# A change to a kernel

A Trainium2 kernel in raw Bass for eight cores. Each change is traced through the code before it is run; then its result is given, and at the end why.

## The inputs

From the reference program:

~~~python
kernel_name = 'mk_adaln_d1_jaxref_1024_f83685'
def setup_inputs(seed: int = 0):
    np.random.seed(seed)
    _w = jnp.asarray
    def _L0_attn_setup():
        import jax, jax.numpy as jnp
        import numpy as np
        B, S, D_IN = (4, 2048, 1024)
        D_Q = D_K = D_V = 1024
        key = jax.random.key(seed)
        ks = jax.random.split(key, 6)
        s = lambda d: 1.0 / np.sqrt(d)
        return {'x': jax.random.normal(ks[0], (B, S, D_IN), dtype=jnp.float32), 'Wk': jax.random.normal(ks[1], (D_K, D_IN), dtype=jnp.float32) * s(D_IN), 'Wq': jax.random.normal(ks[2], (D_Q, D_IN), dtype=jnp.float32) * s(D_IN), 'Wv': jax.random.normal(ks[3], (D_V, D_IN), dtype=jnp.float32) * s(D_IN), 'Wa': jax.random.normal(ks[4], (D_Q, D_K), dtype=jnp.float32) * s(D_K), 'Wb': jax.random.normal(ks[5], (D_V, D_V), dtype=jnp.float32) * s(D_V)}
    _L0_attn_in = _L0_attn_setup()
    def _L0_ffn_setup():
        import jax, jax.numpy as jnp
        import numpy as np
        BITS = 8
        LORA_RANK = 16
        LORA_ALPHA = 32
        SCALING = LORA_ALPHA / LORA_RANK
        def fake_quant_weight(w, bits=BITS):
            qmax = 2.0 ** (bits - 1) - 1
            scale = jnp.max(jnp.abs(w)) / qmax
            wq = jnp.clip(jnp.round(w / scale), -qmax - 1, qmax) * scale
            return w + jax.lax.stop_gradient(wq - w)
        def qat_lora_linear(x, W, b, A, B):
            Wq = fake_quant_weight(W)
            base = jnp.einsum('bsi,oi->bso', x, Wq) + b
            lora = jnp.einsum('bsr,or->bso', jnp.einsum('bsi,ri->bsr', x, A), B)
            return base + SCALING * lora
        key = jax.random.key(seed)
        ks = jax.random.split(key, 9)
        d, f = (1024, 4096)
        s_in = 1.0 / np.sqrt(d)
        s_ff = 1.0 / np.sqrt(f)
        return {'hidden_states': jax.random.normal(ks[0], (4, 2048, d), jnp.float32), 'W_fc': jax.random.normal(ks[1], (f, d), jnp.float32) * s_in, 'b_fc': jnp.zeros((f,), jnp.float32), 'A_fc': jax.random.normal(ks[2], (LORA_RANK, d), jnp.float32) * s_in, 'B_fc': jnp.zeros((f, LORA_RANK), jnp.float32), 'W_proj': jax.random.normal(ks[3], (d, f), jnp.float32) * s_ff, 'b_proj': jnp.zeros((d,), jnp.float32), 'A_proj': jax.random.normal(ks[4], (LORA_RANK, f), jnp.float32) * s_ff, 'B_proj': jnp.zeros((d, LORA_RANK), jnp.float32)}
    _L0_ffn_in = _L0_ffn_setup()
    _L0_c = _w((lambda *s: np.random.randn(*s).astype(np.float32) * 0.05)(4, 1024))
    _L0_wmod = _w((lambda *s: np.random.randn(*s).astype(np.float32) * 0.05)(1024, 6 * 1024) * (1024 ** -0.5))
    _d = {
        "L0_attn_x": _L0_attn_in["x"],
        "L0_attn_Wk": _L0_attn_in["Wk"],
        "L0_attn_Wq": _L0_attn_in["Wq"],
        "L0_attn_Wv": _L0_attn_in["Wv"],
        "L0_attn_Wa": _L0_attn_in["Wa"],
        "L0_attn_Wb": _L0_attn_in["Wb"],
        "L0_ffn_W_fc": _L0_ffn_in["W_fc"],
        "L0_ffn_b_fc": _L0_ffn_in["b_fc"],
        "L0_ffn_A_fc": _L0_ffn_in["A_fc"],
        "L0_ffn_B_fc": _L0_ffn_in["B_fc"],
        "L0_ffn_W_proj": _L0_ffn_in["W_proj"],
        "L0_ffn_b_proj": _L0_ffn_in["b_proj"],
        "L0_ffn_A_proj": _L0_ffn_in["A_proj"],
        "L0_ffn_B_proj": _L0_ffn_in["B_proj"],
        "L0_c": _L0_c,
        "L0_wmod": _L0_wmod,
    }
    _x0 = _d["L0_attn_x"]
    _d["L0_attn_x"] = jax.random.normal(jax.random.fold_in(jax.random.key(seed), 1), (4, 4096, 1024), dtype=_x0.dtype)
    del _x0
    return _d
~~~

## The kernel

This version passes the check below. Parts that the changes do not touch are left out, as marked.

~~~python
import numpy as np
import ml_dtypes
import concourse.bass as bass
import concourse.mybir as mybir
from concourse.bass_utils import run_bass_kernel_spmd
from concourse.alu_op_type import AluOpType as OP
from contextlib import ExitStack
F32 = mybir.dt.float32
BF16 = mybir.dt.bfloat16
AF = mybir.ActivationFunctionType
AX = mybir.AxisListType
S, OWN, D, FF, R = 4096, 2048, 1024, 4096, 16
# ... lines 13 to 21 left out
QUANT_A = [0] * 10 + [2, 2, 2, 2, 2, 2]
QUANT_B = [0] * 9 + [6, 8, 8, 8, 8, 8, 6]
I_FIN = 9
NQO = 6
# ... lines 26 to 55 stand in the diff
    _stage("wv", _c, "wv", _c + 1, len(LOADS) % 4)
N_START = len(LOADS)
RING = (0, 1, 2, 3, 8, 9)
_n = {"wm": 24, "am": 0, "qz": 0}
def _fill(kind, count):
    for _ in range(count):
        k = _n[kind]
        sem = {"wm": "mac", "am": "amx", "qz": "qz2"}[kind]
        _stage(kind, k, sem, k + 1, RING[(len(LOADS) - N_START) % 6])
        _n[kind] = k + 1
N_IT = []
for _i in range(NQT):
    _fill("am", AMAX_A[_i])
    _fill("qz", QUANT_A[_i])
    if _i == I_FIN:
        for _k in range(4):
            _stage("lo", _k, "lora", _k + 1, RING[(len(LOADS) - N_START) % 6])
    if _i >= 2:
        _fill("wm", MACS[_i])
    _fill("am", AMAX_B[_i])
    _fill("qz", QUANT_B[_i])
    N_IT.append(len(LOADS))
PLACE = {what: n for n, what in enumerate(LOADS)}
BEFORE, USES = [], []
for _m in range(len(LOADS)):
    _same = [j for j in range(_m) if SLOT[j] == SLOT[_m]]
# ... lines 82 to 92 stand in the diff
    "gmx", "amx", "amr", "amst", "amg", "fin", "lora", "qz1", "qz2",
    "qf0", "qf1", "qf2", "qf3", "qf4", "qf5", "qp0", "qp1", "qp2", "qp3", "qp4", "qp5",
    "std2", "rs2", "wf0", "wf1", "wf2", "wf3", "wf4", "wf5", "wf6", "wf7",
    "wp0", "wp1", "wp2", "wp3", "gbl", "gbs", "fx0", "fx1", "fxn", "ftr", "fh2",
# ... lines 97 to 99 left out
def build():
# ... lines 101 to 129 left out
    KF = sb("KF", 32768, BF16)
    VT = sb("VT", 32768, BF16)
    R2 = sb("R2", 8192, BF16)
    R1 = sb("R1", 8192, BF16)
    R3 = sb("R3", 8192, BF16)
    ST = sb("ST", 4096)
    XR = sb("XR", 1024)
    MA = sb("MA", 2048)
    BC = sb("BC", 2304)
    QS = sb("QS", 2048, BF16)
    idb = sb("idb", 128, BF16)
    ones = sb("ones", 128)
    epsc = sb("epsc", 1)
# ... lines 143 to 155 left out
    lcol = sb("lcol", 16)
# ... lines 157 to 160 left out
    inv2 = sb("inv2", 2)
    qsc = sb("qsc", 2)
    def stg(n):
        t = SLOT[n]
# ... lines 165 to 176 stand in the diff
    amb = BC[:, 0:256]
    ah = BC[:, 1024:1536].bitcast(BF16)
    ahT = BC[:, 1536:2048].bitcast(BF16)
    qout = [MA[:, 0:512].bitcast(BF16), MA[:, 512:1024].bitcast(BF16)] + [
        R3[:, 4096 + j * 1024:4096 + (j + 1) * 1024] for j in range(4)]
    afc = BC[:, 0:512].bitcast(BF16)
    bfcB = BC[:, 512:1024].bitcast(BF16)
    apj = BC[:, 2048:2304].bitcast(BF16)
    bpjB = MA[:, 1024:1536].bitcast(BF16)
    l1 = MA[:, 1536:1792].bitcast(BF16)
    l2 = MA[:, 1792:2048].bitcast(BF16)
    hid_tiles = [R2, R1]
    gbs_bc, gbb_bc = ST[:, 2048:3072], ST[:, 3072:4096]
    res = [MA[:, 0:1024], XR[:]]
# ... lines 191 to 201 stand in the diff
        o = half * 16384 + ic * 2048 + t0
        return KF[:, o:o + n]
    def kf_tile(kt):
        half, t0 = kt // 16, (kt % 16) * 128
# ... lines 206 to 208 left out
    def bank(b):
        return PS[:, b * 512:(b + 1) * 512]
# ... lines 211 to 214 left out
    BO, BTA, BTB = 4, 6, 7
    COL_BANK = {0: 4, 1: 5, 3: 7, 4: 7}
    sm = {n: es.enter_context(nc.semaphore("s_" + n)) for n in SEMS}
    def st_wait(e, n):
        e.wait_ge(sm["st%d" % SLOT[n]], 16 * USES[n])
# ... lines 220 to 233 left out
    def src_of(kind, k):
        if kind == "wm":
# ... lines 236 to 244 left out
        w = {"wa": wa_in, "wq": wq_in, "wk": wk_in, "wb": wbT_in}[kind]
# ... lines 246 to 254 left out
    with nc.Block() as blk:
        @blk.sync
        def _(e):
            e.dma_start(out=ccol[:], in_=ccol_in).then_inc(sm["ld0"], 16)
            e.dma_start(out=idb[:], in_=idb_in).then_inc(sm["ld0"], 16)
            e.dma_start(out=bfc[:], in_=bfc_in).then_inc(sm["ld0"], 16)
# ... lines 261 to 283 stand in the diff
                while n < N_IT[i]:
                    load(n)
                    n += 1
            all_stored(e, range(32))
# ... lines 288 to 319 left out
            vt3 = VT[:].rearrange("p (h o) -> p h o", h=32)
# ... lines 321 to 339 left out
        def _(e):
            e.memset(ones[:], 1.0)
            e.memset(epsc[:], 1e-5).then_inc(sm["kset"], 1)
            def cast(kind, c, dst):
                n = PLACE[(kind, c)]
# ... lines 345 to 347 left out
            for c in range(8):
                cast("wq", c, wq_sb)
            for c in range(8):
                cast("wk", c, wk_sb)
# ... lines 352 to 359 stand in the diff
                e.wait_ge(sm["qz2"], k + 1)
                e.dma_start(out=w_dst(k), in_=qout[k % NQO]).then_inc(sm[qstore_sem(k)], 16)
            qk = 0
            for i in range(NQT + 2):
                t = i - 2
                if i == 5:
# ... lines 366 to 372 stand in the diff
                                ).then_inc(sm["xr"], 16)
                if i == I_FIN:
                    e.wait_ge(sm["amr"], 2)
                    e.dma_start(out=am_hbm, in_=amr[:]).then_inc(sm["amst"], 16)
# ... lines 377 to 380 left out
                if t >= 0:
                    e.wait_ge(sm["x1v"], 2 * (t + 1))
                    e.dma_start(out=x1_hbm[t * 128:(t + 1) * 128, :], in_=XR[:]
# ... lines 384 to 405 left out
        def _(e):
            def mac(k):
                n = PLACE[("wm", k)]
                seg, kc = k // 8, k % 8
                st_wait(e, n)
                if kc == 0:
                    if seg >= 2:
                        e.wait_ge(sm["mpe"], seg - 1)
                    if k == 0:
                        e.wait_ge(sm["silu"], 1)
                    e.tensor_scalar(out=acc[seg % 2], in0=stg(n), scalar1=scol[:, 0:1],
                                    scalar2=None, op0=OP.mult).then_inc(sm["mac"], 1)
                else:
                    e.wait_ge(sm["mac"], k)
                    e.scalar_tensor_tensor(out=acc[seg % 2], in0=stg(n),
                                           scalar=scol[:, kc:kc + 1], in1=acc[seg % 2],
                                           op0=OP.mult, op1=OP.add).then_inc(sm["mac"], 1)
            def col_evict(seg):
                e.wait_ge(sm["mpe"], seg + 1)
                e.tensor_scalar(out=cols[SEG[seg]][:], in0=bank(COL_BANK[seg])[:, 0:8],
                                scalar1=1.0 if SEG[seg] in ("ca", "cb") else 0.0,
                                scalar2=None, op0=OP.add).then_inc(sm["mev"], 1)
            def gate_evict(seg, nself):
                e.wait_ge(sm["mpe"], seg + 1)
                e.tensor_copy(out=ga_bc, in_=pO).then_inc(sm["gmx"], 1)
                e.wait_ge(sm["gmx"], 3 * nself - 2)
                e.scalar_tensor_tensor(out=acc[seg % 2], in0=ga_bc, scalar=-1.0, in1=ga_bc,
                                       op0=OP.mult, op1=OP.max).then_inc(sm["gmx"], 1)
                e.tensor_scalar(out=ga_bc, in0=ga_bc, scalar1=0.0, scalar2=2.0, op0=OP.is_ge,
                                op1=OP.mult)
                e.wait_ge(sm["gmx"], 3 * nself - 1)
                e.tensor_scalar(out=acc[seg % 2], in0=acc[seg % 2], scalar1=0.25, scalar2=None, op0=OP.max
                                ).then_inc(sm["gmx"], 1)
                e.wait_ge(sm["gmx"], 3 * nself)
                e.scalar_tensor_tensor(out=ga_bc, in0=ga_bc, scalar=-1.0, in1=acc[seg % 2],
                                       op0=OP.add, op1=OP.mult).then_inc(sm["mev"], 1)
            def ln_stats(k):
                n = PLACE[("x", k)]
# ... lines 444 to 450 left out
            def ln_apply(k):
                n = PLACE[("x", k)]
                e.wait_ge(sm["lstd"], k + 1)
                e.reciprocal(out=rstd1[:, k:k + 1], in_=std1[:, k:k + 1]).then_inc(sm["rstd"], 1)
                e.wait_ge(sm["rstd"], k + 1)
                if k % 2 == 1:
                    e.scalar_tensor_tensor(out=nmr1[:, k:k + 1], in0=mv[:, 2 * k:2 * k + 1],
# ... lines 458 to 463 stand in the diff
                                    scalar1=mv[:, 2 * k:2 * k + 1], scalar2=rstd1[:, k:k + 1],
                                    op0=OP.subtract, op1=OP.mult).then_inc(sm["xn"], 1)
            def own_block(b):
                e.wait_ge(sm["kfe"], 4 * (b + 1))
                if b == 0:
                    e.wait_ge(sm["mev"], 2)
                if b >= 2:
                    e.wait_ge(sm["qmm"], 8 * (b - 1))
                for ic in range(8):
                    i_ = e.tensor_scalar(out=R3[:, (b % 2) * 4096 + ic * 512:
                                                (b % 2) * 4096 + (ic + 1) * 512],
                                         in0=kf(0, ic, b * 512, 512),
                                         scalar1=cols["ca"][:, ic:ic + 1],
                                         scalar2=cols["sa"][:, ic:ic + 1],
                                         op0=OP.mult, op1=OP.add)
                i_.then_inc(sm["hown"], 1)
            for k in range(4):
                ln_stats(k)
                if k >= 1:
                    ln_apply(k - 1)
            for j in range(16):
                mac(j)
                if j % 4 == 3:
                    k = 4 + j // 4
                    ln_stats(k)
                    ln_apply(k - 1)
                if j == 13:
                    col_evict(0)
            ln_apply(7)
            col_evict(1)
            own_block(0)
            for k in range(8, 32):
# ... lines 496 to 503 stand in the diff
                st_wait(e, n)
                e.tensor_reduce(out=amt[:, k:k + 1], in_=stg(n), axis=AX.X, op=OP.max,
                                apply_absolute_value=True).then_inc(sm["amx"], 1)
            def quant1(k):
                n = PLACE[("qz", k)]
# ... lines 509 to 511 left out
            def scales():
                e.wait_ge(sm["amx"], 64)
                for m in range(2):
                    e.tensor_reduce(out=amr[:, m:m + 1], in_=amt[:, m * 32:(m + 1) * 32],
                                    axis=AX.X, op=OP.max).then_inc(sm["amr"], 1)
# ... lines 517 to 530 left out
            def lora_ops():
                e.memset(l1, 0.0)
                e.memset(l2, 0.0)
                for k, (dst, w, sc) in enumerate(((afc, 1024, None), (bfcB, 1024, inv2[:, 0:1]),
                                                  (apj, 512, None), (bpjB, 1024, inv2[:, 1:2]))):
                    n = PLACE[("lo", k)]
                    st_wait(e, n)
                    if sc is None:
                        e.tensor_copy(out=dst, in_=stg(n)[:, 0:w]).then_inc(sm["lora"], 1)
# ... lines 540 to 546 stand in the diff
                                         in0=bankT(BTB)[:, ic * 128:(ic + 1) * 128],
                                         scalar1=cols["ca"][:, ic:ic + 1],
# ... lines 549 to 554 stand in the diff
                    e.tensor_tensor(out=XR[:, vc * 512:(vc + 1) * 512], in0=bank(BO + vc),
                                    in1=XR[:, vc * 512:(vc + 1) * 512], op=OP.add
                                    ).then_inc(sm["x1v"], 1)
                e.wait_ge(sm["x1v"], 2 * t + 2)
                e.bn_stats(out=bst[:, 0:6], in_=XR[:, 0:512])
                e.bn_stats(out=bst[:, 6:12], in_=XR[:, 512:1024]).then_inc(sm["bns"], 1)
                e.wait_ge(sm["bns"], 33 + t)
                e.bn_aggr(out=mv2[:, 2 * t:2 * t + 2], in_=bst[:, 0:12]).then_inc(sm["ln2"], 1)
            def sums(t):
                c, m = (t % 2) * 8, (t % 2) * 8
                e.wait_ge(sm["expB"], t + 1)
                e.scalar_tensor_tensor(out=lcol[:, c + 2:c + 3], in0=lcol[:, c:c + 1],
                                       scalar=mcol[:, m + 4:m + 5], in1=lcol[:, c + 1:c + 2],
                                       op0=OP.mult, op1=OP.add).then_inc(sm["linv"], 1)
                e.wait_ge(sm["linv"], 2 * t + 1)
                e.reciprocal(out=lcol[:, c + 3:c + 4], in_=lcol[:, c + 2:c + 3]
# ... lines 571 to 573 left out
                e.tensor_copy(out=alphaT[:, g * 1024:(g + 1) * 1024], in_=bankT(BTA)
                              ).then_inc(sm["tAe"], 1)
            mk, ak, qk = 16, 0, 0
            for i in range(NQT):
# ... lines 578 to 597 stand in the diff
                if i == 1:
                    gate_evict(2, 1)
                if i == I_FIN:
                    scales2()
                    lora_ops()
                for _j in range(MACS[i]):
                    mac(mk)
# ... lines 605 to 623 left out
                if i == 1:
                    for g in range(16):
                        e.wait_ge(sm["vmm"], (g // 2) * 2 + 2)
                        if g == 0:
                            e.wait_ge(sm["mev"], 3)
                        o = g * 512
                        e.tensor_tensor(out=wvb[:, o:o + 512],
                                        in0=bank((6, 7, 4, 5)[g % 4]),
                                        in1=ga_bc[:, (g % 2) * 512:(g % 2 + 1) * 512], op=OP.mult
# ... lines 633 to 640 stand in the diff
                    e.wait_ge(sm["ftr"], kt - 1)
                e.tensor_scalar(out=QS[:, (kt % 2) * 1024:(kt % 2 + 1) * 1024],
                                in0=ST[:, (kt % 2) * 1024:(kt % 2 + 1) * 1024],
                                scalar1=mv2[:, 2 * kt:2 * kt + 1], scalar2=rstd2[:, kt:kt + 1],
                                op0=OP.subtract, op1=OP.mult).then_inc(sm["fxn"], 1)
            def ff_evict(kt):
# ... lines 647 to 650 left out
                for ic in range(8):
                    o = ic * 512 + tt * 128
                    i_ = e.tensor_scalar(out=h2(tb)[:, o:o + 128],
# ... lines 654 to 657 left out
                i_.then_inc(sm["fh2"], 1)
            def ff_l1(tb):
                e.wait_ge(sm["l1mm"], tb + 1)
                e.tensor_copy(out=l1, in_=bank(BTA)).then_inc(sm["l1e"], 1)
# ... lines 662 to 666 left out
            ff_norm(0)
            for kt in range(4):
                if kt + 1 < 4:
# ... lines 670 to 676 stand in the diff
            e.tensor_scalar(out=gbs_bc, in0=gbs_bc, scalar1=qsc[:, 1:2], scalar2=None,
                            op0=OP.mult).then_inc(sm["gbs"], 1)
            e.wait_ge(sm["std2"], 2)
# ... lines 680 to 682 left out
            for tb in range(4):
# ... lines 684 to 686 left out
                for j in range(4):
                    e.tensor_copy(out=l2[32 * j:32 * j + 16, :],
                                  in_=bank(0)[32 * j:32 * j + 16, :]).then_inc(sm["l2e"], 1)
                for tt in range(4):
# ... lines 691 to 693 left out
                    for vc in range(2):
# ... lines 695 to 697 left out
                        e.tensor_tensor(out=tmp, in0=bank(BO + vc),
# ... lines 699 to 710 left out
        def _(e):
            e.wait_ge(sm["ld0"], 48)
            e.activation(out=scol[:], in_=ccol[:], func=AF.Silu).then_inc(sm["silu"], 1)
            def cast(kind, c, dst):
                n = PLACE[(kind, c)]
                st_wait(e, n)
                e.activation(out=dst[:, c * 1024:(c + 1) * 1024], in_=stg(n), func=AF.Copy
                             ).then_inc(sm[kind], 1)
            def std_dev(k):
                e.wait_ge(sm["lnv"], k + 1)
                e.activation(out=std1[:, k:k + 1], in_=mv[:, 2 * k + 1:2 * k + 2], func=AF.Sqrt,
                             bias=epsc[:, 0:1]).then_inc(sm["lstd"], 1)
            def keys(k):
                e.wait_ge(sm["xtr"], k + 1)
                if k == 16:
                    e.wait_ge(sm["mmm"], 16)
                e.activation(out=kf_tile(k),
                             in_=bankT(BTA + k % 2).rearrange("p (i t) -> p i t", i=8),
                             func=AF.Copy).then_inc(sm["kfe"], 1)
            def ln_apply(k):
                n = PLACE[("x", k)]
                st_wait(e, n)
                e.wait_ge(sm["nmean"], k // 2 + 1)
                if k == 17:
                    e.wait_ge(sm["t2mm"], 16)
                e.activation(out=VT[:, k * 1024:(k + 1) * 1024], in_=stg(n), func=AF.Identity,
                             scale=rstd1[:, k:k + 1], bias=nmr1[:, k:k + 1]
                             ).then_inc(sm["xnp"], 1)
# ... lines 739 to 754 stand in the diff
                             ).then_inc(sm["t2a"], 1)
            def fold2(g):
                e.wait_ge(sm["mmm"], g + 1)
                e.activation(out=m_sb[:, g * 512:(g + 1) * 512], in_=bank(g % 6), func=AF.Copy
                             ).then_inc(sm["ma"], 1)
            for c in range(8):
                cast("wa", c, wa_sb)
            for g in range(16):
                fold1(g)
            e.wait_ge(sm["kset"], 1)
            std_dev(0)
            std_dev(1)
            for g in range(16):
                fold2(g)
                if g in (1, 3):
                    std_dev(2 + g // 2)
                    ln_apply(g)
                if g >= 8 and g % 2 == 0:
                    keys((g - 8) // 2)
                if g == 10 or g == 14:
                    std_dev(4 + (g - 10) // 4)
            ln_apply(5)
            keys(4)
            std_dev(6)
            keys(5)
            std_dev(7)
            ln_apply(7)
            keys(6)
            keys(7)
            std_dev(8)
# ... lines 785 to 802 stand in the diff
                e.activation(out=alphaT[:, o:o + 1024], in_=bankT(BTA), func=AF.Copy
                             ).then_inc(sm["tBe"], 1)
            def quant2(k):
# ... lines 806 to 808 left out
                if k == 0:
                    e.wait_ge(sm["mev"], 6)
                e.activation(out=qout[k % NQO], in_=stg(PLACE[("qz", k)]), func=AF.Copy,
                             bias=-MAGIC).then_inc(sm["qz2"], 1)
            def heads(i):
# ... lines 814 to 818 left out
                e.activation(out=ah, in_=pO, func=AF.Copy, scale=lcol[:, c + 3:c + 4]
                             ).then_inc(sm["ahv"], 1)
            qk = 0
            for i in range(NQT):
# ... lines 823 to 829 left out
                e.wait_ge(sm["mA"], i + 1)
                if i >= 1:
                    e.wait_ge(sm["trA"], 2 * i)
# ... lines 833 to 851 stand in the diff
            e.activation(out=std2[:, 0:14], in_=mv2[:, 1:28:2], func=AF.Sqrt,
                         bias=epsc[:, 0:1]).then_inc(sm["std2"], 1)
            evict_b(15, 0)
            evict_b(15, 1)
            heads(15)
            for tb in range(4):
                for oc in range(32):
                    e.wait_ge(sm["fc"], tb * 32 + oc + 1)
                    if tb == 0 and oc == 0:
                        e.wait_ge(sm["pv"], 16)
                    if tb == 0 and oc == 16:
                        e.wait_ge(sm["op"], 32)
                    if tb > 0 and oc == 0:
                        e.wait_ge(sm["pj"], 8 * tb)
                    e.activation(out=hid(oc), in_=bank(oc % 8), func=AF.Gelu,
                                 bias=bfc[:, oc:oc + 1], scale=qsc[:, 0:1]
                                 ).then_inc(sm["gelu"], 1)
                if tb == 0:
                    e.wait_ge(sm["ln2"], 16)
                    e.activation(out=std2[:, 14:16], in_=mv2[:, 29:32:2], func=AF.Sqrt,
                                 bias=epsc[:, 0:1]).then_inc(sm["std2"], 1)
        @blk.tensor
        def _(e):
            def mm(out, lhsT, rhs, k, n):
                return e.matmul(out=out, lhsT=lhsT, rhs=rhs, start=(k == 0), stop=(k == n - 1))
            def t2(g, c):
                kc, h = g // 2, g % 2
                return mm(bank(g % 8), wa_sb[:, c * 1024 + kc * 128:c * 1024 + (kc + 1) * 128],
                          wq_sb[:, c * 1024 + h * 512:c * 1024 + (h + 1) * 512], c, 8)
            for c in range(8):
                e.wait_ge(sm["wa"], c + 1)
                e.wait_ge(sm["wq"], c + 1)
                for g in range(8):
                    i_ = t2(g, c)
                    if c == 7:
                        i_.then_inc(sm["t2mm"], 1)
            for g in range(8, 16):
                e.wait_ge(sm["t2a"], g - 7)
                for c in range(8):
                    i_ = t2(g, c)
                i_.then_inc(sm["t2mm"], 1)
            def tokens(k):
                e.wait_ge(sm["xnp" if k % 2 else "xn"], k // 2 + 1)
                if k == 0:
                    e.wait_ge(sm["ld0"], 48)
                if k >= 2:
                    e.wait_ge(sm["kfe"], k - 1)
                for ic in range(8):
                    i_ = e.transpose(out=bankT(BTA + k % 2)[:, ic * 128:(ic + 1) * 128],
                                     in_=VT[:, k * 1024 + ic * 128:k * 1024 + (ic + 1) * 128],
                                     identity=idb[:])
                i_.then_inc(sm["xtr"], 1)
            e.wait_ge(sm["wk"], 8)
            e.wait_ge(sm["t2a"], 16)
            for g in range(16):
# ... lines 907 to 909 left out
                for kc in range(8):
                    i_ = mm(bank(g % 6),
                            t2_sb[:, kc * 1024 + ic * 128:kc * 1024 + (ic + 1) * 128],
                            wk_sb[:, kc * 1024 + h * 512:kc * 1024 + (h + 1) * 512], kc, 8)
                i_.then_inc(sm["mmm"], 1)
                if g >= 7 and g % 2 == 1 and g < 15:
                    tokens((g - 7) // 2)
            def mod_cols(seg):
                e.wait_ge(sm["mac"], 8 * (seg + 1))
                for ic in range(8):
                    i_ = e.matmul(out=bank(COL_BANK[seg])[:, ic:ic + 1],
                                  lhsT=acc[seg % 2][:, ic * 128:(ic + 1) * 128],
                                  rhs=ones[:, 0:1], start=True, stop=True)
                i_.then_inc(sm["mpe"], 1)
            def mod_gate(seg):
                e.wait_ge(sm["mac"], 8 * (seg + 1))
                for h in range(2):
                    i_ = e.matmul(out=bank(BO + h), lhsT=ones[:],
                                  rhs=acc[seg % 2][:, h * 512:(h + 1) * 512],
                                  start=True, stop=True)
                i_.then_inc(sm["mpe"], 1)
            def vfold(ic):
                for h in range(2):
                    b_ = (6, 7, 4, 5)[(2 * ic + h) % 4]
                    for c in range(8):
                        i_ = mm(bank(b_),
                                wv_sb[:, ic * 1024 + c * 128:ic * 1024 + (c + 1) * 128],
                                wb_sb[:, c * 1024 + h * 512:c * 1024 + (h + 1) * 512], c, 8)
                    i_.then_inc(sm["vmm"], 1)
            def query_mm(n):
# ... lines 940 to 949 stand in the diff
            e.wait_ge(sm["ma"], 12)
            e.wait_ge(sm["kset"], 1)
            for k in range(4, 7):
                if k == 5:
                    mod_cols(0)
                tokens(k)
            tokens(7)
# ... lines 957 to 968 stand in the diff
                    for jb in range(4):
                        i_ = mm(bank(jb), QS[:, p * 1024 + oc * 128:p * 1024 + (oc + 1) * 128],
                                kf(half, oc, jb * 512, 512), oc, 8)
                if part == 3:
                    i_.then_inc(sm["sB" if half else "sA"], 1)
            def flip(alpha, g, sem):
                for j in range(8):
                    jb = g * 8 + j
                    i_ = e.transpose(out=bankT(BTA)[:, j * 128:(j + 1) * 128],
                                     in_=alpha[:, jb * 128:(jb + 1) * 128], identity=idb[:])
                i_.then_inc(sm[sem], 1)
            def values(i, j0, j1):
                for jc in range(j0, j1):
                    for vc in range(2):
                        i_ = mm(bank(BO + vc), alphaT[:, jc * 128:(jc + 1) * 128],
                                VT[:, jc * 1024 + vc * 512:jc * 1024 + (vc + 1) * 512], jc, 32)
                if j1 == 32:
                    i_.then_inc(sm["pv"], 1)
            def heads_t(t):
                e.wait_ge(sm["ahv"], t + 1)
                for ic in range(8):
                    i_ = e.transpose(out=bankT(BTB)[:, ic * 128:(ic + 1) * 128],
                                     in_=ah[:, ic * 128:(ic + 1) * 128], identity=idb[:])
                i_.then_inc(sm["aht"], 1)
            def out_proj(t):
                e.wait_ge(sm["ahe"], t + 1)
                for vc in range(2):
                    for ic in range(8):
# ... lines 997 to 1036 stand in the diff
                    if i >= 2:
                        e.wait_ge(sm["x1v"], 2 * (i - 1))
                    values(i - 1, 0, 16)
                e.wait_ge(sm["expA"], i + 1)
                if i == 0:
# ... lines 1042 to 1047 stand in the diff
                if i == 1:
                    values(0, 28, 32)
                    e.wait_ge(sm["wb"], 8)
                    for ic in range(8):
# ... lines 1052 to 1064 left out
            def ff_tokens(kt):
# ... lines 1066 to 1068 left out
                for ic in range(8):
                    i_ = e.transpose(out=bankT(BTA + kt % 2)[:, ic * 128:(ic + 1) * 128],
                                     in_=QS[:, (kt % 2) * 1024 + ic * 128:
                                            (kt % 2) * 1024 + (ic + 1) * 128], identity=idb[:])
                i_.then_inc(sm["ftr"], 1)
            def ff_l1(tb):
# ... lines 1075 to 1077 left out
                for ic in range(8):
                    i_ = mm(bank(BTA), afc[:, ic * 128:(ic + 1) * 128],
                            h2(tb)[:, ic * 512:(ic + 1) * 512], ic, 8)
                i_.then_inc(sm["l1mm"], 1)
            def ff_group(tb, G):
# ... lines 1083 to 1086 left out
                elif tb > 0 and G == 0:
                    e.wait_ge(sm["gelu"], n0)
                    e.wait_ge(sm["l2e"], 4 * tb)
                elif tb > 0:
# ... lines 1091 to 1093 left out
                for j in range(4):
                    e.matmul(out=bank((G * 4 + j) % 8),
                             lhsT=bfcB[32 * j:32 * (j + 1), G * 128:(G + 1) * 128],
                             rhs=l1[32 * j:32 * (j + 1), :], start=True, stop=False)
                for j in range(4):
                    oc = G * 4 + j
                    for ic in range(8):
                        o = ic * 4096 + oc * 128
                        i_ = e.matmul(out=bank(oc % 8), lhsT=KF[:, o:o + 128],
                                      rhs=h2(tb)[:, ic * 512:(ic + 1) * 512],
                                      start=False, stop=(ic == 7))
                    i_.then_inc(sm["fc"], 1)
            e.wait_ge(sm["tAe"], 32)
            e.wait_ge(sm["expB"], 16)
            flip(alphaB, 0, "trB")
            heads_t(14)
# ... lines 1110 to 1120 left out
            heads_t(15)
# ... lines 1122 to 1125 left out
            for tb in range(4):
                for hc in range(32):
                    e.wait_ge(sm["gelu"], tb * 32 + max(hc + 1, 25))
                    j = hc % 4
                    i_ = e.matmul(out=bank(0)[32 * j:32 * j + 16, :],
                                  lhsT=apj[:, hc * 16:(hc + 1) * 16], rhs=hid(hc),
                                  start=(hc < 4), stop=(hc >= 28))
                    if hc >= 28:
                        i_.then_inc(sm["l2mm"], 1)
                for tt in range(4):
                    kt = tb * 4 + tt
                    for vc in range(2):
                        if kt > 0:
                            e.wait_ge(sm["pjm"], 2 * (kt - 1) + vc + 1)
                        for hc in range(32):
# ... lines 1141 to 1143 left out
                            e.matmul(out=bank(BO + vc), lhsT=hid(hc)[:, tt * 128:(tt + 1) * 128],
                                     rhs=VT[:, o:o + 512], start=(hc == 0), stop=False)
                        if tt == 0 and vc == 0:
                            e.wait_ge(sm["l2e"], 4 * (tb + 1))
                        e.matmul(out=bank(BO + vc), lhsT=l2[:, tt * 128:(tt + 1) * 128],
# ... lines 1149 to 1162 left out
def kernel(L0_attn_x, L0_attn_Wk, L0_attn_Wq, L0_attn_Wv, L0_attn_Wa, L0_attn_Wb,
# ... lines 1164 to 1172 left out
    for j in range(4):
        for ic in range(8):
            lora[0, :, ic * 128 + 32 * j:ic * 128 + 32 * j + R] = \
                a_fc[:, ic * 128:(ic + 1) * 128].T
        for g in range(8):
            oc = 4 * g + j
            lora[1, 32 * j:32 * j + R, g * 128:(g + 1) * 128] = \
                b_fcB[oc * 128:(oc + 1) * 128, :].T
# ... lines 1181 to 1215 left out
~~~

## The check

Each version is built for the chip and then run in the instruction-level simulator with its race detector on. The run must end, and the outputs must be finite and agree with the reference within bounds. A version can fail by a data race, a semaphore race, a deadlock, NaN or inf, wrong values, a read of memory that it has not written, or a refusal by the build. The simulator fills memory that was never written with NaN and refuses most reads of bytes that still belong to an earlier tile.

## Change 1, to the kernel above

~~~diff
--- before.py
+++ after.py
@@ -26,30 +26,32 @@
 LOADS = []
 FREED = []
 SLOT = []
+RING0 = (0, 1, 2, 3, 10, 11, 12, 13, 4, 5, 6, 7)
+RING1 = (4, 5, 6, 7, 0, 1, 2, 3)
 def _stage(kind, k, sem, count, slot):
     LOADS.append((kind, k))
     FREED.append((sem, count))
     SLOT.append(slot)
-def _wm(k, ring):
-    _stage("wm", k, "mac", k + 1, len(LOADS) % ring)
-def _x(k):
-    _stage("x", k, "xnp" if k % 2 else "xn", k // 2 + 1, len(LOADS) % 8)
+def _wm(k, slot):
+    _stage("wm", k, "mac", k + 1, slot)
+def _x(k, slot):
+    _stage("x", k, "xnp" if k % 2 else "xn", k // 2 + 1, slot)
 for _c in range(8):
-    _stage("wa", _c, "wa", _c + 1, len(LOADS) % 8)
-    _stage("wq", _c, "wq", _c + 1, len(LOADS) % 8)
+    _stage("wa", _c, "wa", _c + 1, RING0[len(LOADS) % 12])
+    _stage("wq", _c, "wq", _c + 1, RING0[len(LOADS) % 12])
 for _c in range(8):
-    _stage("wk", _c, "wk", _c + 1, len(LOADS) % 8)
+    _stage("wk", _c, "wk", _c + 1, RING0[len(LOADS) % 12])
 for _k in range(4):
-    _x(_k)
+    _x(_k, RING0[len(LOADS) % 12])
 for _k in range(16):
-    _wm(_k, 8)
+    _wm(_k, RING0[len(LOADS) % 12])
     if _k % 4 == 3:
-        _x(4 + _k // 4)
+        _x(4 + _k // 4, RING0[len(LOADS) % 12])
 for _k in range(8, 32):
-    _x(_k)
+    _x(_k, RING1[len(LOADS) % 8])
 N_X = len(LOADS)
 for _k in range(8):
-    _wm(16 + _k, 4)
+    _wm(16 + _k, len(LOADS) % 4)
 for _c in range(8):
     _stage("wb", _c, "wb", _c + 1, len(LOADS) % 4)
 for _c in range(8):
@@ -82,11 +84,11 @@
     BEFORE.append(_same[-1] if _same else None)
     USES.append(len(_same) + 1)
 SEMS = (
-    "ld0", "kset", "silu", "st0", "st1", "st2", "st3", "st4", "st5", "st6", "st7", "st8", "st9",
+    "ld0", "kset", "silu", "st0", "st1", "st2", "st3", "st4", "st5", "st6", "st7", "st8", "st9", "st10", "st11", "st12", "st13",
     "wa", "wq", "wk", "wv", "wb", "mac", "mpe", "mev", "gbst",
     "t2mm", "t2a", "mmm", "ma", "vmm", "vev",
     "bns", "lnv", "lstd", "rstd", "nmean", "xn", "xnp", "xtr", "kfe", "hown", "qmm", "qev",
-    "qs0", "qs1", "qs2", "qs3", "qs4", "qs5", "qs6", "qs7", "ql0", "ql1",
+    "qb0", "qb1", "qb2", "qb3", "ql0", "ql1",
     "sA", "sB", "mA", "nm", "expA", "expB", "corr", "resc", "linv",
     "trA", "trB", "tAe", "tBe", "pv", "ahv", "aht", "ahe", "op", "x1v", "ln2",
     "xr", "x1s0", "x1s1", "x1s2", "x1s3",
@@ -165,12 +167,14 @@
         if t < 4:
             return ST[:, t * 1024:(t + 1) * 1024]
         if t < 8:
-            return R1[:, (t - 4) * 2048:(t - 3) * 2048].bitcast(F32)
-        return R3[:, (t - 8) * 2048:(t - 7) * 2048].bitcast(F32)
+            return R2[:, (t - 4) * 2048:(t - 3) * 2048].bitcast(F32)
+        if t < 10:
+            return R3[:, (t - 8) * 2048:(t - 7) * 2048].bitcast(F32)
+        return VT[:, 8192 + (t - 10) * 2048:8192 + (t - 9) * 2048].bitcast(F32)
     wa_sb, wq_sb = VT[:, 16384:24576], VT[:, 24576:32768]
     wk_sb, t2_sb = KF[:, 16384:24576], KF[:, 24576:32768]
     wb_sb, wv_sb = R3[:], R1[:]
-    m_sb, wvb = R2[:], R1[:]
+    m_sb, wvb = R1[:], R1[:]
     alphaA, alphaB, alphaT = R2[:, 0:2048], R2[:, 2048:4096], R2[:, 4096:8192]
     acc = [MA[:, 0:1024], MA[:, 1024:2048]]
     ga_bc = BC[:, 0:1024]
@@ -191,11 +195,17 @@
     tmp = BC[:, 1024:1536]
     def hid(oc):
         return hid_tiles[oc // 16][:, (oc % 16) * 512:(oc % 16 + 1) * 512]
+    def q_bank(n):
+        return n % 4 if n < 24 else 4 + n % 2
+    def tokens_after(n):
+        if n < 8:
+            return 8 + n // 2 if n % 2 == 1 else None
+        return n + 4 if n < 24 else None
     def qring(n):
         t = n % 8
         if t < 4:
-            return QS[:, t * 512:(t + 1) * 512]
-        return BC[:, 1024 + (t - 4) * 256:1024 + (t - 3) * 256].bitcast(BF16)
+            return BC[:, 1024 + t * 256:1024 + (t + 1) * 256].bitcast(BF16)
+        return XR[:, (t - 4) * 256:(t - 3) * 256].bitcast(BF16)
     def h2(tb):
         return R3[:, (tb % 2) * 4096:(tb % 2 + 1) * 4096]
     def kf(half, ic, t0, n):
@@ -261,23 +271,25 @@
             def load(n):
                 if BEFORE[n] is not None:
                     e.wait_ge(sm[FREED[BEFORE[n]][0]], FREED[BEFORE[n]][1])
-                if SLOT[n] >= 8 and BEFORE[n] is None:
+                if SLOT[n] in (8, 9) and BEFORE[n] is None:
                     e.wait_ge(sm["vmm"], 16)
                 e.dma_start(out=stg(n), in_=src_of(*LOADS[n])
                             ).then_inc(sm["st%d" % SLOT[n]], 16)
-            for n in range(N_X + 4):
+            n_q = PLACE[("x", 20)]
+            for n in range(n_q):
                 load(n)
-            for s in range(8):
-                e.wait_ge(sm["qs%d" % s], 16 * 4)
+            e.wait_ge(sm["qb0"], 16 * 8)
             for i in range(2):
                 e.dma_start(out=QS[:, i * 1024:(i + 1) * 1024], in_=q_hbm[i]
                             ).then_inc(sm["ql%d" % i], 16)
-            for n in range(N_X + 4, N_START):
+            for n in range(n_q, N_START):
                 load(n)
             n = N_START
             for i in range(NQT):
                 if i >= 1 and i + 1 < NQT:
                     e.wait_ge(sm["sB"], i)
+                    if (i + 1) % 4 == 0:
+                        e.wait_ge(sm["qb%d" % ((i + 1) // 4)], 16 * 8)
                     p = (i + 1) % 2
                     e.dma_start(out=QS[:, p * 1024:(p + 1) * 1024], in_=q_hbm[i + 1]
                                 ).then_inc(sm["ql%d" % p], 16)
@@ -352,8 +364,6 @@
             e.wait_ge(sm["qmm"], 32)
             for c in range(8):
                 cast("wb", c, wb_sb)
-            e.wait_ge(sm["xn"], 16)
-            e.wait_ge(sm["xnp"], 16)
             for c in range(8):
                 cast("wv", c, wv_sb)
             def quant_store(k):
@@ -366,7 +376,10 @@
                     e.wait_ge(sm["mev"], 6)
                     e.dma_start(out=gb_hbm, in_=ga_bc[0:1, :]).then_inc(sm["gbst"], 16)
                 if t >= 0:
-                    if t >= 1:
+                    if t == 0:
+                        for b in range(4):
+                            e.wait_ge(sm["qb%d" % b], 16 * 8)
+                    else:
                         e.wait_ge(sm["x1s%d" % ((t - 1) // 4)], 16 * ((t - 1) % 4 + 1))
                         e.wait_ge(sm["ln2"], t)
                     e.dma_start(out=XR[:], in_=x_in[t * 128:(t + 1) * 128, :]
@@ -458,6 +471,8 @@
                                            scalar=-1.0, in1=rstd1[:, k:k + 1], op0=OP.mult,
                                            op1=OP.mult).then_inc(sm["nmean"], 1)
                 else:
+                    if k == 8:
+                        e.wait_ge(sm["xnp"], 4)
                     if k == 16:
                         e.wait_ge(sm["t2mm"], 16)
                     e.tensor_scalar(out=VT[:, k * 1024:(k + 1) * 1024], in0=stg(n),
@@ -496,8 +511,8 @@
                 ln_stats(k)
                 if k > 8:
                     ln_apply(k - 1)
-                if k in (10, 14, 18):
-                    own_block({10: 1, 14: 2, 18: 3}[k])
+                if k in (9, 13, 20):
+                    own_block({9: 1, 13: 2, 20: 3}[k])
             ln_apply(31)
             def amax(k):
                 n = PLACE[("am", k)]
@@ -540,7 +555,7 @@
                     else:
                         e.tensor_scalar(out=dst, in0=stg(n)[:, 0:w], scalar1=sc, scalar2=None,
                                         op0=OP.mult).then_inc(sm["lora"], 1)
-            def head_rows(t):
+            def head_scale(t):
                 e.wait_ge(sm["aht"], t + 1)
                 for ic in range(8):
                     i_ = e.tensor_scalar(out=ahT[:, ic * 128:(ic + 1) * 128],
@@ -549,6 +564,7 @@
                                          scalar2=cols["sa"][:, ic:ic + 1],
                                          op0=OP.mult, op1=OP.add)
                 i_.then_inc(sm["ahe"], 1)
+            def residual(t):
                 e.wait_ge(sm["xr"], 16 * (t + 1))
                 for vc in range(2):
                     e.wait_ge(sm["op"], 2 * t + vc + 1)
@@ -578,20 +594,20 @@
                 m = (i % 2) * 8
                 if i >= 1:
                     sums(i - 1)
+                if i == 5:
+                    gate_evict(5, 2)
+                if i >= 2:
+                    head_scale(i - 2)
                 for _j in range(AMAX_A[i]):
                     amax(ak)
                     ak += 1
                 for _j in range(QUANT_A[i]):
                     quant1(qk)
                     qk += 1
-                if i == I_FIN:
-                    scales()
+                if i >= 2:
+                    residual(i - 2)
                 if i == 3 or i == 4:
                     col_evict(i)
-                if i == 5:
-                    gate_evict(5, 2)
-                if i >= 2:
-                    head_rows(i - 2)
                 e.wait_ge(sm["sA"], i + 1)
                 e.tensor_reduce(out=mcol[:, m:m + 1], in_=pE, axis=AX.X, op=OP.max, negate=True
                                 ).then_inc(sm["mA"], 1)
@@ -633,8 +649,11 @@
                                         ).then_inc(sm["vev"], 1)
                 evict_a(i, 0)
                 evict_a(i, 1)
+                if i == I_FIN - 1:
+                    scales()
             sums(15)
-            head_rows(14)
+            head_scale(14)
+            residual(14)
             def ff_norm(kt):
                 e.wait_ge(sm["fx%d" % (kt % 2)], 16 * (kt // 2 + 1))
                 if kt >= 2:
@@ -670,7 +689,8 @@
                     ff_norm(kt + 1)
                 ff_evict(kt)
             ff_l1(0)
-            head_rows(15)
+            head_scale(15)
+            residual(15)
             e.wait_ge(sm["gbl"], 32)
             e.tensor_tensor(out=gbb_bc, in0=gbs_bc, in1=gbb_bc, op=OP.mult).then_inc(sm["gbs"], 1)
             e.wait_ge(sm["gbs"], 1)
@@ -739,16 +759,16 @@
             def queries(n):
                 oc = n % 8
                 e.wait_ge(sm["qmm"], n + 1)
-                if n >= 8:
-                    e.wait_ge(sm["qs%d" % (n % 8)], 16 * (n // 8))
-                e.activation(out=qring(n), in_=bank(n % 4), func=AF.Copy,
+                if n >= 8 and n % 8 == 0:
+                    e.wait_ge(sm["qb%d" % (n // 8 - 1)], 16 * 8)
+                e.activation(out=qring(n), in_=bank(q_bank(n)), func=AF.Copy,
                              scale=cols["ca"][:, oc:oc + 1]).then_inc(sm["qev"], 1)
             def query_store(n):
                 b, oc = n // 8, n % 8
                 e.wait_ge(sm["qev"], n + 1)
                 e.dma_start(out=q_hbm[b * 4:(b + 1) * 4, :, oc, :].rearrange("a p q -> p a q"),
                             in_=qring(n).rearrange("p (a q) -> p a q", a=4)
-                            ).then_inc(sm["qs%d" % (n % 8)], 16)
+                            ).then_inc(sm["qb%d" % b], 16)
             def fold1(g):
                 e.wait_ge(sm["t2mm"], g + 1)
                 e.activation(out=t2_sb[:, g * 512:(g + 1) * 512], in_=bank(g % 8), func=AF.Copy
@@ -785,18 +805,22 @@
             std_dev(9)
             std_dev(10)
             ln_apply(9)
-            for n in range(32):
+            def next_tokens(k):
+                if k + 3 < 32:
+                    std_dev(k + 3)
+                if k + 2 < 32 and k % 2 == 1:
+                    ln_apply(k + 2)
+                keys(k)
+            for n in range(24):
                 queries(n)
                 if n >= 1:
                     query_store(n - 1)
-                k = n if n >= 16 else 8 + n // 2 if n % 2 == 1 else None
-                if k is not None:
-                    if k + 3 < 32:
-                        std_dev(k + 3)
-                    if k + 2 < 32 and k % 2 == 1:
-                        ln_apply(k + 2)
-                    keys(k)
-            query_store(31)
+                if tokens_after(n) is not None:
+                    next_tokens(tokens_after(n))
+            query_store(23)
+            for k in range(28, 32):
+                next_tokens(k)
+            e.activation(out=lcol[:, 15:16], in_=epsc[:, 0:1], func=AF.Exp)
             def evict_b(i, g):
                 e.wait_ge(sm["trB"], 2 * i + g + 1)
                 o = 2048 + g * 1024
@@ -833,19 +857,37 @@
                 if i >= 2:
                     e.wait_ge(sm["linv"], 2 * (i - 1))
                 if i == 0:
-                    e.wait_ge(sm["qmm"], 32)
+                    queries(24)
+                    query_store(24)
+                    queries(25)
+                    query_store(25)
+                    e.wait_ge(sm["xn"], 16)
                 e.activation(out=alphaA, in_=pE, func=AF.Exp, bias=mcol[:, m:m + 1],
                              accum_out=lcol[:, c:c + 1]).then_inc(sm["expA"], 1)
                 for _j in range(QUANT_B[i]):
                     quant2(qk)
                     qk += 1
+                if i == 0:
+                    for n in range(26, 29):
+                        queries(n)
+                        query_store(n)
                 e.wait_ge(sm["nm"], 3 * i + 3)
                 e.activation(out=mcol[:, m + 4:m + 5], in_=mcol[:, m + 3:m + 4], func=AF.Exp
                              ).then_inc(sm["corr"], 1)
+                if i == 0:
+                    queries(29)
                 if i >= 1:
                     e.wait_ge(sm["trB"], 2 * i)
                 e.activation(out=alphaB, in_=pE, func=AF.Exp, bias=mcol[:, m + 1:m + 2],
                              accum_out=lcol[:, c + 1:c + 2]).then_inc(sm["expB"], 1)
+                if i == 0:
+                    query_store(29)
+                    for n in range(30, 32):
+                        queries(n)
+                        query_store(n)
+                if i == 1:
+                    for b in range(4):
+                        e.wait_ge(sm["qb%d" % b], 16 * 8)
                 if i >= 1:
                     heads(i - 1)
             e.wait_ge(sm["ln2"], 14)
@@ -940,10 +982,12 @@
                 b, oc = n // 8, n % 8
                 if oc == 0:
                     e.wait_ge(sm["hown"], b + 1)
-                if n >= 4:
+                if n >= 4 and n < 24:
                     e.wait_ge(sm["qev"], n - 3)
+                elif n >= 26:
+                    e.wait_ge(sm["qev"], n - 1)
                 for ic in range(8):
-                    i_ = mm(bank(n % 4), m_sb[:, ic * 1024 + oc * 128:ic * 1024 + (oc + 1) * 128],
+                    i_ = mm(bank(q_bank(n)), m_sb[:, ic * 1024 + oc * 128:ic * 1024 + (oc + 1) * 128],
                             R3[:, (b % 2) * 4096 + ic * 512:(b % 2) * 4096 + (ic + 1) * 512],
                             ic, 8)
                 i_.then_inc(sm["qmm"], 1)
@@ -957,12 +1001,10 @@
             mod_cols(1)
             e.wait_ge(sm["ma"], 16)
             e.wait_ge(sm["mev"], 2)
-            for n in range(32):
+            for n in range(24):
                 query_mm(n)
-                if n >= 16:
-                    tokens(n)
-                elif n % 2 == 1:
-                    tokens(8 + n // 2)
+                if tokens_after(n) is not None:
+                    tokens(tokens_after(n))
             def scores(i, half, part):
                 p = i % 2
                 for oc in (2 * part, 2 * part + 1):
@@ -997,40 +1039,48 @@
                         i_ = mm(bank(BO + vc), ahT[:, ic * 128:(ic + 1) * 128],
                                 wvb[:, ic * 1024 + vc * 512:ic * 1024 + (vc + 1) * 512], ic, 8)
                     i_.then_inc(sm["op"], 1)
-            e.wait_ge(sm["qev"], 32)
+            e.wait_ge(sm["qev"], 24)
             e.wait_ge(sm["kfe"], 16)
             for i in range(NQT):
                 e.wait_ge(sm["ql%d" % (i % 2)], 16 * (i // 2 + 1))
-                if i >= 1:
-                    e.wait_ge(sm["expB"], i)
-                if i == 3:
-                    mod_cols(3)
-                if i == 4:
-                    e.wait_ge(sm["mev"], 4)
-                    mod_cols(4)
                 if i == 5:
                     e.wait_ge(sm["ahv"], i - 1)
                     mod_gate(5)
+                if i >= 2:
+                    heads_t(i - 2)
+                if i >= 1:
+                    e.wait_ge(sm["expB"], i)
                 scores(i, 0, 0)
+                if i == 0:
+                    tokens(28)
+                    tokens(29)
                 if i >= 1:
                     e.wait_ge(sm["tAe"], 2 * i)
                     flip(alphaB, 0, "trB")
                 scores(i, 0, 1)
-                if i >= 2:
-                    if i >= 3 and i <= 5:
-                        e.wait_ge(sm["mev"], i + 1)
-                    heads_t(i - 2)
+                if i == 0:
+                    tokens(30)
                 if i >= 1:
                     e.wait_ge(sm["tBe"], 2 * i - 1)
                     flip(alphaB, 1, "trB")
                 scores(i, 0, 2)
                 if i == 1:
+                    e.wait_ge(sm["qev"], 32)
                     mod_gate(2)
                 if i >= 2:
                     if i == 2:
                         e.wait_ge(sm["vev"], 16)
+                    if i == 5:
+                        e.wait_ge(sm["mev"], 6)
                     out_proj(i - 2)
+                if i == 3 or i == 4:
+                    mod_cols(i)
+                if i == 0:
+                    tokens(31)
                 scores(i, 0, 3)
+                if i == 0:
+                    for n in range(24, 28):
+                        query_mm(n)
                 if i >= 1:
                     if i == 1:
                         e.wait_ge(sm["gmx"], 1)
@@ -1042,6 +1092,9 @@
                     e.wait_ge(sm["kfe"], 32)
                 for part in range(4):
                     scores(i, 1, part)
+                if i == 0:
+                    for n in range(28, 32):
+                        query_mm(n)
                 if i >= 1:
                     e.wait_ge(sm["tBe"], 2 * i)
                     values(i - 1, 16, 28)
~~~

### Trace

1. The diff in order.
 - Staging: RING0 has 12 slots (48 loads), RING1 has 8 for x8..x31. Slots 10-13 are new, with semaphores st10..st13.
 - SEMS: qs0..qs7 are replaced by qb0..qb3, one per batch of eight query stores.
 - `stg`: slots 4-7 move R1 to R2; slots 10-13 lie in VT 8192..16384. m_sb moves R2 to R1.
 - `q_bank` (banks 0-3, then 4-5 from n=24) and `tokens_after` are new; qring moves to BC 1024..2048 and XR.
 - Sync: loads up to x20, waits qb0 at 128, loads QS; later QS loads wait on qb.
 - Gpsimd: xn/xnp waits before the wv cast go; the first XR load waits for all qb.
 - Vector: a wait on xnp 4 at k=8; own_block at k=9, 13, 20; head_rows split; scales moved to the end of trip 8.
 - Scalar: queries wait on qb once per batch; the loop is cut to 24; the last eight queries go into softmax trip 0.
 - Tensor: query and token order, bank waits, and the order inside score trips.

2. Ring arithmetic. Loads 0..23 are wa, wq, wk; 24..27 are x0..x3; 28..47 are wm0..wm15 with x4..x7 at 32, 37, 42, 47. 48 is a multiple of both 12 and 8, so x8 takes RING1[0] = slot 4, x12 slot 0, x24 slot 4 and x31 slot 3. x20 is load 60.

3. Can the VT staging be overwritten early? Slots 10-13 last hold loads 40..43: wm10, wm11, x6, wm12. ln_apply(8) writes VT 8192..9216, inside slot 10. On vector it follows mac(15), which waits mac at 15, so wm10..wm12 have completed; x6 is applied on vector too. Scalar's ln_apply(9) writes the other half of slot 10 after nmean 5, which vector raises after those same macs. wa_sb starts at 16384, beyond slot 13's end at 16384. The regions are disjoint in time.

4. Does the xnp wait at k=8 close a cycle? Scalar's ln_apply(7) needs nmean 4, raised in vector's ln_apply(7), which precedes the loop over 8..31. That wait can be met.

5. m_sb in R1: fold2 writes R1 and no staging slot lies there any longer. wv goes into R1 only after `e.wait_ge(sm["qmm"], 32)`, when every query matmul has read m_sb. The removed xn/xnp waits protected staging in R1, which has gone.

6. alphaA and alphaB over R2: x24 and x26 are read by vector and covered by `e.wait_ge(sm["xn"], 16)`; x25 and x27 are read by scalar's own earlier activations, and scalar's waits on xtr in `keys` cover them, since `tokens` waits xnp first. alphaT is written after trA, hence after expA. This ordering holds.

7. The query ring and its new semaphores, on scalar. The lines are
 `if n >= 8 and n % 8 == 0: e.wait_ge(sm["qb%d" % (n // 8 - 1)], 16 * 8)` in queries, and
 `.then_inc(sm["qb%d" % b], 16)` with b = n // 8 in query_store. The loop is
 `for n in range(24): queries(n); if n >= 1: query_store(n - 1)`, followed by `tokens_after`.
 Trip n=0: queries(0), no store. Trip n=1: queries(1), then query_store(0), so qb0 goes to 16. Trip n=7: queries(7), then query_store(6), the seventh store, so qb0 can reach 7 × 16 = 112; next_tokens(11) follows.
 Trip n=8: queries(8) begins with qmm 9 and then waits qb0 ≥ 128. The eighth increment of qb0 belongs to query_store(7), which stands after queries(8) in the same trip on the same engine.

8. Can anything else supply the missing 16? The name qb0 is new with this diff, so lines that did not change cannot increment it. In the diff the only incrementing line is query_store, and b = 0 only for n = 0..7. Stores 0..6 give 112 and no more. In the old code queries(8) waited on qs0 at 16, raised by store 0, so trailing by one store was harmless; a whole-batch wait with the same trailing store is not. Could scalar issue query_store(7) ahead of the wait? The wait and the DMA trigger are in one engine's instruction stream, and by the Trainium skill's DMA page a semaphore wait happens on the issuing sequencer before dispatch, so the trigger behind it does not leave.

9. Does scalar reach n=8 at all? tokens(8)..tokens(11) follow n=1, 3, 5, 7. Trip 7 asks for std_dev(14) and ln_apply(13); loads up to x19 precede sync's wait on qb0. own_block(1) at k=9 needs kfe 8, which keys 4..7 give before the loop. query_mm(8) needs hown 2 and qev 5, both met, so qmm can reach 9. Scalar therefore gets to the qb0 wait and stops there.

10. Who else stops? Sync waits qb0 at 128 before QS and x20; vector runs out of x tiles or lnv/lstd progress; tensor waits qev. Nothing breaks the stall.

11. Earlier races before that point? Query banks 0-3 follow `ma` 16; mod_cols uses 4 and 5; tokens use 6 and 7. qring slots 0..7 are each written once before n=8, in BC 1024..2048 and XR, which no printed earlier line touches. The remaining places (the last eight queries, banks 4-5, XR's residual load, mod_cols reorder) come only after the stall.

12. Weighing: scalar waits for 128 on a semaphore whose eighth contribution it would issue itself only after the wait. The count stays at 112 on every schedule, and this comes before any of the later reorderings. The expected result is a hang.

Verdict before the run: it deadlocks (chance of passing: 3 in 100).

### Result

The version deadlocked.

~~~text
DeadlockException: Deadlock detected!
simulate(): machine quiescent with 5 timeline(s) still parked — deadlock:
  Core 0: DVE waits for ACT, ACT waits for DVE.
  Core 0: DVE is stuck at I-1221 (EventSemaphore, just before kernel.py:488): s_kfe (Sem140) is 11 and must be >= 12. ACT I-3050 (Activation, kernel.py:747) would add 1, but comes 6 instructions after I-3044, where ACT is stuck; 20 more instructions would add to it.
  Core 0: ACT is stuck at I-3044 (EventSemaphore, just before kernel.py:741): s_lnv (Sem133) is 14 and must be >= 15. DVE I-1235 (BNStatsAggregate, kernel.py:463) would add 1, but comes 14 instructions after I-1221, where DVE is stuck; 17 more instructions would add to it.
  Core 0: SP is stuck at I-157 (EventSemaphore, just before kernel.py:283): s_qb0 (Sem144) is 112 and must be >= 128. ACT I-3055 (DMACopy, kernel.py:769) would add 16, but comes 11 instructions after I-3044, where ACT is stuck.
  Core 0: PE is stuck at I-4497 (EventSemaphore, just before kernel.py:942): s_xnp (Sem138) is 6 and must be >= 7. ACT I-3048 (Activation, kernel.py:756) would add 1, but comes 4 instructions after I-3044, where ACT is stuck; 9 more instructions would add to it.
  Core 0: PL is stuck at I-708 (EventSemaphore, just before kernel.py:358): s_qmm (Sem142) is 10 and must be >= 32. PE I-4515 (Matmult, kernel.py:918) would add 1, but comes 18 instructions after I-4497, where PE is stuck; 21 more instructions would add to it.
~~~

## Trying a fix

The message shows a DVE-ACT cycle that step 9 of the trace missed. DVE is in `own_block(2)`, which the change put at k=13, and needs kfe 12, that is `keys(11)`; kfe is 11. On ACT, `next_tokens(11)` first runs `std_dev(14)`, which needs lnv 15. DVE raises that only in `ln_stats(14)`, at k=14. `ln_apply(13)` on ACT also needs nmean 7, raised at k=14. So, with ACT's order left as it is, block 2 must not come before k=14, its old place; the first change line at fault is `if k in (9, 13, 20):`. Behind it waits the fault of steps 7 and 8: SP sees qb0 at 112 of 128, and `queries(8)` would wait for that 128 before ACT issues `query_store(7)`. The store must precede the wait, which also serves qb1 at n=16.

~~~diff
--- before.py
+++ after.py
@@ -512,6 +512,6 @@
                 if k > 8:
                     ln_apply(k - 1)
-                if k in (9, 13, 20):
-                    own_block({9: 1, 13: 2, 20: 3}[k])
+                if k in (9, 14, 20):
+                    own_block({9: 1, 14: 2, 20: 3}[k])
             ln_apply(31)
             def amax(k):
@@ -813,7 +813,7 @@
                 keys(k)
             for n in range(24):
-                queries(n)
                 if n >= 1:
                     query_store(n - 1)
+                queries(n)
                 if tokens_after(n) is not None:
                     next_tokens(tokens_after(n))
~~~

At k=14 both lnv 15 and nmean 7 precede `own_block(2)`, so `keys(11)` can run. Stores 0..7 then give qb0 its 128 before `queries(8)`, and stores 8..15 serve `queries(16)`. `own_block(3)` at k=20 needs kfe 16 and qmm 16, both reachable with x tiles up to 20. The risk is in the later reorderings: `scales()` in trip 8 depends on the left-out AMAX counts, and the queries inside softmax trip 0 have not yet been run. Chance of passing: 80 in 100.

The patched version passed the check.

The run confirms the two hunks together, neither alone; the patched version was not run on a chip. Both cure. `own_block(2)` gives up its one-trip advance. The store moves ahead at every n, though only n=8 and n=16 need it: at the other trips ACT's wait on qev n now stands before `queries(n)`, a little more order than needed. By the code, moving the store only at n=8 and n=16 would also do; that was not run.

## Why change 1 failed

The rule comes from the code: each engine's stream is in order, so a wait can be met only if the increments that it counts do not stand behind that wait, on its own engine or through a wait of another engine. The old trips 10, 14, 18 kept block 2 behind the stats that scalar reads ahead for, and the old per-slot semaphores let the store trail by one. The second fault breaks the same rule on one engine: a wait for a whole batch must follow that batch's last store. The Trainium skill's hang page lists unsatisfiable waits as a hang cause, so a chip would hang too.

The trace in hindsight. The forecast of a deadlock was right, but by a wrong cause: the qb0 wait in `queries(8)` was never reached.

Step 9 decided it. It says "Scalar therefore gets to the qb0 wait and stops there". Scalar stops in trip 7 at `std_dev(14)`; the step lists `std_dev(14)` but does not test it against `own_block(2)` at k=13.

Step 10: "vector runs out of x tiles or lnv/lstd progress" is false: vector stands at the kfe wait of `own_block(2)`. "tensor waits qev" is false: it stands at xnp 6 against 7.

Step 12: "scalar waits for 128" did not happen in this run.

Steps 7 and 8 count a real second fault (112 of 128), which scalar did not reach in this run.

To carry over. When a block with a cross-engine wait moves to an earlier loop trip, list what the other engine must do before that increment, and check that none of it needs a later trip of the same loop.
